# A change to a kernel

A Trainium2 kernel in raw Bass. Each change is traced through the code before it is run; then its result is given, and at the end why.

## The inputs

From the reference program:

~~~python
kernel_name = 'mk_gnn_ffn_d2_gnn_r32_cc86c4'
~~~

The reference program's inputs, by name, type and shape:

~~~text
x: float32 [256, 512]
src: int32 [4352]
dst: int32 [4352]
edge_attr_512: float32 [4352, 512]
L0_gnn_W: float32 [512, 512]
L0_gnn_b: float32 [512]
L0_gnn_diffusion_weights: float32 [4]
L0_ffn_Wr: float32 [512, 4]
L0_ffn_br: float32 [4]
L0_ffn_Wgate: float32 [4, 512, 4]
L0_ffn_bgate: float32 [4, 4]
L0_ffn_W1: float32 [16, 512, 64]
L0_ffn_W3: float32 [16, 512, 64]
L0_ffn_W2: float32 [16, 64, 512]
L1_gnn_path_coeffs: float32 [64]
L1_gnn_path_indices: int32 [64, 3]
L1_ffn_controller: float32 [512, 16, 4]
L1_ffn_f1: float32 [512, 16, 4, 32]
L1_ffn_f2: float32 [16, 4, 32, 512]
~~~

## The kernel

This version passes the check below. Parts that the changes do not touch are left out, as marked.

~~~python
import concourse.bass as bass
from concourse import mybir
from contextlib import ExitStack
def graph_and_experts(nc, x, src, dst, edge, gnn_w, gnn_b, diff_w, wr, br, wgate, bgate,
                      w1, w3, w2, coef, paths, ctrl, f1, f2, out):
    F32, BF16, I32 = mybir.dt.float32, mybir.dt.bfloat16, mybir.dt.int32
    ALU, ACT, AX = mybir.AluOpType, mybir.ActivationFunctionType, mybir.AxisListType
    P = 128
    N, D = x.shape
    H = N // P
    KC = D // P
    E = src.shape[0]
    T = E // P
    NP = coef.shape[0]
    U = 32
    NS = D // U
    G = wr.shape[1]
    EX = wgate.shape[1]
    HC = w2.shape[0] // P
    STEPS = diff_w.shape[0] - 1
    TG = 16
    NG = N // TG
    ES = ctrl.shape[1]
    FC = f2.shape[0] // P
    EQ = ES // FC
    FE = P // EQ
    PH = P // TG
    BLOCKS = [10, 14, 10]
    FIRST = [0, 10, 24]
    KEPT = [5, 5, 4]
    PT = 4
    SB = (NS * U).bit_length() - 1
    PG = 16
    NB = len(BLOCKS)
    QT = -(-T // 4)
    BMAX = max(BLOCKS)
    LATE = FIRST[2]
    SLOTS = 7
    DR = 2
    SPLIT = 5
    assert sum(BLOCKS) == T and STEPS == 3
    with ExitStack() as ctx:
        def sb(name, shape, dt=F32):
            return ctx.enter_context(nc.sbuf_tensor(name, shape, dt))
        def sem(name):
            return ctx.enter_context(nc.semaphore(name))
        psum = ctx.enter_context(nc.psum_tensor("psum", [P, 8 * 512], F32))
        bank = [psum[:, i * 512:(i + 1) * 512] for i in range(8)]
        def path_sums(k):
            return psum[:, bass.ds(k * PT + 4 * 512, PT * U)]
        xs = sb("xs", [P, H, D])
        xn = sb("xn", [P, H, D])
        edges = sb("edges", [P, T, D])
        src_t = sb("src_t", [P, H, T * P], BF16)
        big = sb("big", [P, KC * D + 2 * KC * w1.shape[1] + HC * D + T * N + 2 * T + 3 * NP])
        prod = sb("prod", [P, SLOTS, BMAX, U])
        dst_oh = sb("dst_oh", [P, DR, N])
        xparts = sb("xparts", [P, 3, H, D], BF16)
        ident = sb("ident", [P, P])
        iota_b = sb("iota_b", [P, N], BF16)
        node_id = sb("node_id", [P, H])
        zero_b = sb("zero_b", [P, P], BF16)
        coef_b = sb("coef_b", [P, NP])
        path_w = sb("path_w", [1, NP], I32)
        idx_f = sb("idx_f", [P, 2, T])
        stats = sb("stats", [P, H, 6])
        mv = sb("mv", [P, H, 2])
        rstd = sb("rstd", [P, H])
        root = sb("root", [P, H + 1])
        eps = sb("eps", [P, 1])
        small = prod[:].rearrange("p s t u -> p (s t u)")
        def carve(base, dt_size=4):
            at = [0]
            flat = base
            def take(shape, dt=F32):
                n = 1
                for s in shape:
                    n *= s
                words = n if dt != BF16 else (n + 1) // 2
                v = flat[:, at[0]:at[0] + words]
                at[0] += words
                assert at[0] <= flat.shape[1], (at[0], flat.shape)
                if dt != F32:
                    v = v.bitcast(dt)
                names = "abcd"[:len(shape)]
                if len(shape) > 1:
                    v = v.rearrange(f"p ({' '.join(names)}) -> p {' '.join(names)}",
                                    **{c: s for c, s in zip(names, shape)})
                return v
            return take
        take = carve(big[:, :])
        w_sb = take([KC, D])
        w1_sb = take([KC, w1.shape[1]])
        w3_sb = take([KC, w3.shape[1]])
        w2_sb = take([HC, D])
        src_oh = take([T, N], BF16)
        dst_ohb = take([T, N], BF16)
        idx_i = take([2, T], I32)
        path_i = take([NP, 3], I32)[0:1]
        take = carve(big[:, :])
        x1g = [take([BLOCKS[0], D]), take([BLOCKS[1], D])]
        sum_room = [take([BLOCKS[0], D]), take([BLOCKS[1] - KEPT[1], D])]
        kept_sums = [sum_room[0][:, 0:KEPT[0], :], x1g[1][:, 0:KEPT[1], :], sum_room[0][:, 0:KEPT[2], :]]
        rest_sums = [sum_room[0][:, KEPT[0]:, :], sum_room[1], sum_room[0][:, KEPT[2]:, :]]
        take = carve(x1g[1][:, KEPT[1]:, :].rearrange("p t f -> p (t f)"))
        sum_parts = take([SPLIT, 3, D], BF16)
        dst_split = take([SPLIT, N], BF16)
        late = edges[:, LATE:T, :].rearrange("p t f -> p (t f)")
        take = carve(late)
        xnT = take([KC, N])
        bias_b = take([D])
        eye = take([H, N])
        adj = take([H, N])
        cur = take([H, D])
        cmat = take([H, N])
        link_b = take([H, N], BF16)
        rsum = take([H, 1])
        rinv = take([H, 1])
        w0sum = take([H, 1])
        series, series2 = (xparts[:, k].rearrange("p h d -> p (h d)").bitcast(F32).rearrange("p (h n) -> p h n", h=H)
                           for k in range(2))
        src_bc = carve(small)([T * P], BF16)
        take = carve(late)
        take([KC, N])
        hT = take([HC, N])
        gate = [take([N]), take([N])]
        twT = take([N])
        spread = take([HC * P])
        src_b = take([T], BF16)
        ident_b = take([P], BF16)
        dw_b = take([STEPS + 1])
        route_bias = take([G + EX])
        tw_sb = take([H * EX])
        w_cat = take([KC, G + EX])
        take = carve(edges[:, 0:LATE, :].rearrange("p t f -> p (t f)"))
        f1_sb = take([KC, f1.shape[1]])
        f2_lo = take([6, D])
        ctrl_sb = take([KC, ES])
        f2_hi = carve(late)([FC - 6, D])
        take = carve(big[:, :])
        xnT2 = take([KC, N])
        logit = take([N])
        tie = take([N])
        top = take([NG])
        permT = take([N])
        permT_b = take([N], BF16)
        select = take([FC * P], BF16)
        group_of = take([PH])
        perm_bd = take([H, PH, ES])
        yT = take([KC, ES, NG])
        perm_f = take([FC, N])
        inner = take([FC, NG])
        z = take([FC, N])
        def load_words(engine, words, n):
            regs = [engine.alloc_register(f"{engine.engine.name}_word{i}") for i in range(n, n + PG)]
            engine.load(regs, path_w[0:1, n % NP:n % NP + PG])
            for i, r in enumerate(regs):
                words[n + i] = engine.snap(r, donate=True, min_val=0, max_val=2 ** (3 * SB) - 1)
        def column(words, n, k):
            v = words[n]
            if k:
                v = v // 2 ** (SB * k)
            if k < 2:
                v = v % 2 ** SB
            return nc.s_assert_within(v, 0, (NS - 1) * U,
                                      skip_runtime_bounds_check_because="segment numbers are below the segments")
        def scatter_order(b):
            tiles = [FIRST[b] + i % BLOCKS[b] for i in range(KEPT[b], KEPT[b] + BLOCKS[b])]
            return [(FIRST[b] + i, t) for i, t in enumerate(tiles)]
        def tile_sums(b, t):
            i = t - FIRST[b]
            return kept_sums[b][:, i, :] if i < KEPT[b] else rest_sums[b][:, i - KEPT[b], :]
        def scatter_paths(b):
            n = BLOCKS[b - 1] if b else 0
            return [1 + i * (NP - 4) // n for i in range(n)]
        def gather_paths(b):
            n = BLOCKS[b + 1] if b + 1 < NB else 0
            return [3 + i * (NP - 4) // n for i in range(n)]
        scatter_tile = {n: t for b in range(NB) for n, t in scatter_order(b)}
        split_tiles = [t for _, t in scatter_order(NB - 1)][BLOCKS[NB - 1] - SPLIT:]
        def gather_bank(t):
            return bank[(0, 1, 2, 4, 5, 6, 7, 3)[t % 8]] if t < BLOCKS[0] else bank[0]
        def copied_before(t):
            return (min(t, BLOCKS[0]) + 1) // 2 + max(t - BLOCKS[0], 0)
        def sum_banks(b):
            return [4, 5, 6, 7] + [1] * (KEPT[b] - PT)
        def banks_before(b):
            return sum(len(sum_banks(i)) for i in range(b))
        def perm_bank(j):
            return bank[6 + j % 2] if j < 4 else bank[j - 4]
        def f2_sb(c):
            return f2_lo[:, c, :] if c < 6 else f2_hi[:, c - 6, :]
        x_in, idx_in, w_in, w1_in, w3_in, w2_in = (sem(n) for n in
                                                   ("x_in", "idx_in", "w_in", "w1_in", "w3_in", "w2_in"))
        edge_in = [sem(f"edge_in{b}") for b in range(NB)]
        ctrl_in, f1_in, f2_in, f2b_in, small_in, stored = (sem(n) for n in ("ctrl_in", "f1_in", "f2_in", "f2b_in", "small_in", "stored"))
        bias_in, path_in, packed = sem("bias_in"), sem("path_in"), sem("packed")
        made = sem("made")
        const = sem("const")
        chain = sem("chain")
# ... lines 201 to 205 left out
        cnt_ps, link_ready, sym_ps, adj_ready = (sem(n) for n in ("cnt_ps", "link_ready", "sym_ps", "adj_ready"))
        cmat_ready, s2_ps, s3_ps, series_ready, series2_ready = (
            sem(n) for n in ("cmat_ready", "s2_ps", "s3_ps", "series_ready", "series2_ready"))
        diff_ps, relu_done = sem("diff_ps"), sem("relu_done")
        logit_ps, route_in, exp_done, tw_ready, twT_ps, twT_ready = (
            sem(n) for n in ("logit_ps", "route_in", "exp_done", "tw_ready", "twT_ps", "twT_ready"))
        up_ps, gated, hid, tw_ps, hid_w, down_ps, x2_ready = (
            sem(n) for n in ("up_ps", "gated", "hid", "tw_ps", "hid_w", "down_ps", "x2_ready"))
        part_a, part_r = sem("part_a"), sem("part_r")
        gat_ps, gathered, gathered_odd = sem("gat_ps"), sem("gathered"), sem("gathered_odd")
# ... lines 216 to 223 left out
        pf_ps, pf_ready, in_ps, in_low, in_high, z_ready, res_ps, fin = (
            sem(n) for n in ("pf_ps", "pf_ready", "in_ps", "in_low", "in_high", "z_ready", "res_ps", "fin"))
        sel_ready = sem("sel_ready")
        neg_ready, dist_made = sem("neg_ready"), sem("dist_made")
        block = ctx.enter_context(nc.Block())
        def halves(ap):
            return ap.rearrange("(h p) f -> p h f", p=P)
        def rows(ap):
            return ap.rearrange("(c p) n -> p c n", p=P)
        edge_v = edge.rearrange("(p t) f -> p t f", p=P)
        @block.sync
        def _(sp):
            sp.dma_start(idx_i[:, 0], src.rearrange("(p t) -> p t", p=P)).then_inc(idx_in, 16)
            sp.dma_start(idx_i[:, 1], dst.rearrange("(p t) -> p t", p=P)).then_inc(idx_in, 16)
            sp.dma_start(xs[:], halves(x)).then_inc(x_in, 16)
            sp.dma_start(bias_b, gnn_b.rearrange("(o n) -> o n", o=1).broadcast_to([P, D])).then_inc(bias_in, 16)
            sp.dma_start(dw_b, diff_w.rearrange("(o n) -> o n", o=1).broadcast_to([P, STEPS + 1])).then_inc(bias_in, 16)
            sp.dma_start(w_sb, rows(gnn_w)).then_inc(w_in, 16)
            sp.dma_start(w1_sb, rows(w1)).then_inc(w1_in, 16)
            sp.dma_start(w3_sb, rows(w3)).then_inc(w3_in, 16)
            sp.dma_start(w2_sb, rows(w2)).then_inc(w2_in, 16)
            for b in range(NB - 1):
                t = FIRST[b]
                sp.dma_start(edges[:, t:t + BLOCKS[b], :], edge_v[:, t:t + BLOCKS[b], :]).then_inc(edge_in[b], 16)
            sp.wait_ge(x2_ready, H)
            sp.dma_start(edges[:, LATE:T, :], edge_v[:, LATE:T, :]).then_inc(edge_in[NB - 1], 16)
            sp.wait_ge(mults, NP * (NB - 1))
            sp.dma_start(ctrl_sb, rows(ctrl)).then_inc(ctrl_in, 16)
            sp.dma_start(f1_sb, rows(f1)).then_inc(f1_in, 16)
            sp.dma_start(f2_lo, rows(f2)[:, 0:6, :]).then_inc(f2_in, 16)
            sp.wait_ge(mults, NP * NB)
            sp.dma_start(f2_hi, rows(f2)[:, 6:FC, :]).then_inc(f2b_in, 16)
            for h in range(H):
                sp.wait_ge(fin, h + 1)
                sp.dma_start(halves(out)[:, h, :], xs[:, h, :]).then_inc(stored, 16)
            sp.wait_ge(stored, 16 * H)
        @block.gpsimd
        def _(pool):
            def eye_of(ap, base, made_at):
                pool.wait_ge(made, made_at)
                return nc.gpsimd.affine_select(out=ap, in_=ap, compare_op=ALU.not_equal, fill=1.0, base=base,
                                               pattern=[[-1, ap.shape[-1]]], channel_multiplier=1)
            nc.gpsimd.memset(ident[:], 0.0).then_inc(made, 1)
            nc.gpsimd.memset(ident_b, 0.0).then_inc(made, 1)
            nc.gpsimd.memset(eye, 0.0).then_inc(made, 1)
            nc.gpsimd.memset(zero_b[:], 0.0).then_inc(const, 1)
            nc.gpsimd.iota(iota_b[:], pattern=[[1, N]], base=0, channel_multiplier=0,
                           allow_small_or_imprecise_dtypes=True).then_inc(const, 1)
            nc.gpsimd.iota(node_id[:], pattern=[[P, H]], base=0, channel_multiplier=1,
                           allow_small_or_imprecise_dtypes=True).then_inc(const, 1)
            nc.gpsimd.memset(eps[:], 1e-5).then_inc(const, 1)
            eye_of(ident[:], 0, 1).then_inc(const, 1)
            eye_of(ident_b, 0, 2).then_inc(const, 1)
            for h in range(H):
                eye_of(eye[:, h, :], P * h, 3).then_inc(const, 1)
            pool.wait_ge(xn_ready, 2 * H)
            nc.gpsimd.memset(spread[0:EX, :], 0.0).then_inc(made, 1)
            pool.wait_ge(made, 4)
            sp_v = spread[0:EX, :].rearrange("k (e j) -> k e j", e=EX)
            nc.gpsimd.affine_select(out=sp_v, in_=sp_v, compare_op=ALU.not_equal, fill=1.0, base=0,
                                    pattern=[[-1, EX], [0, HC * P // EX]], channel_multiplier=1).then_inc(sel_ready, 1)
            def clear(b):
                if b == 0:
                    pool.wait_ge(x2_ready, H)
                if b >= 2:
                    pool.wait_ge(scattered, FIRST[b - 1])
                nc.gpsimd.memset(rest_sums[b], 0.0).then_inc(cleared, 1)
            clear(0)
            clear(1)
            for b in range(NB):
                if b + 2 < NB:
                    clear(b + 2)
            pool.wait_ge(x3_ready, H)
            nc.gpsimd.memset(select[0:ES, :], 0.0).then_inc(made, 1)
            nc.gpsimd.memset(group_of, 1.0).then_inc(made, 1)
            nc.gpsimd.iota(tie[0:ES, :].rearrange("p (g t) -> p g t", t=TG), pattern=[[0, NG], [1, TG]], base=0,
                           channel_multiplier=0, allow_small_or_imprecise_dtypes=True).then_inc(sel_ready, 1)
            pool.wait_ge(made, 6)
            nc.gpsimd.affine_select(out=group_of, in_=group_of, compare_op=ALU.is_ge, fill=0.0, base=0,
                                    pattern=[[-TG, PH]], channel_multiplier=1).then_inc(made, 1)
            pool.wait_ge(made, 7)
            nc.gpsimd.affine_select(out=group_of, in_=group_of, compare_op=ALU.is_ge, fill=0.0, base=TG - 1,
                                    pattern=[[TG, PH]], channel_multiplier=-1).then_inc(sel_ready, 1)
            se_v = select[0:ES, :].rearrange("k (e j) -> k e j", e=ES)
            nc.gpsimd.affine_select(out=se_v, in_=se_v, compare_op=ALU.not_equal, fill=1.0, base=0,
                                    pattern=[[-1, ES], [0, FE]], channel_multiplier=1).then_inc(sel_ready, 1)
        @block.scalar
        def _(act):
            act.dma_start(route_bias[:, 0:G], br.rearrange("(o n) -> o n", o=1).broadcast_to([P, G])).then_inc(small_in, 16)
            act.dma_start(route_bias[:, G:], bgate.rearrange("(o n) -> o n", o=1).broadcast_to([P, EX])).then_inc(small_in, 16)
            act.dma_start(w_cat[:, :, 0:G], rows(wr)).then_inc(small_in, 16)
            act.dma_start(w_cat[:, :, G:], rows(wgate)).then_inc(small_in, 16)
            act.dma_start(coef_b[:], coef.rearrange("(o n) -> o n", o=1).broadcast_to([P, NP])).then_inc(small_in, 16)
            act.dma_start(path_i, paths.rearrange("(o n) k -> o n k", o=1)).then_inc(path_in, 16)
            def root_of_variance(n, h):
                act.wait_ge(var_ready, H * n + h + 1)
                nc.scalar.activation(root[:, h:h + 1], mv[:, h, 1:2], ACT.Sqrt, bias=eps[:]).then_inc(root_ready, 1)
            def copy_xnT(stage, to):
                act.wait_ge(xnT_ps, 2 * stage + 1)
                nc.scalar.activation(to[:, 0:2, :].rearrange("p c n -> p (c n)"), bank[0], ACT.Copy)\
                    .then_inc(xnT_ready, 1)
            act.wait_ge(const, 4)
            def copy_broadcast(lo, hi):
                for q in range(lo, hi):
                    n = min(4, T - 4 * q) * P
                    act.wait_ge(bc_ps, q + 1)
                    nc.scalar.activation(src_bc[:, q * 512:q * 512 + n], bank[6 + q % 2][:, 0:n], ACT.Copy)\
                        .then_inc(bc_copied, 1)
            nc.scalar.activation(root[:, H:H + 1], eps[:], ACT.Sqrt)
            copy_broadcast(0, 3)
            for h in range(H):
                root_of_variance(0, h)
            copy_broadcast(3, QT)
            copy_xnT(0, xnT)
            act.wait_ge(xnT_ps, 2)
            nc.scalar.activation(xnT[:, 2:4, :].rearrange("p c n -> p (c n)"), bank[1], ACT.Copy).then_inc(xnT_ready, 1)
            act.wait_ge(xnT_ready, 2)
            for h in range(H):
                act.wait_ge(diff_ps, h + 1)
                nc.scalar.activation(xn[:, h, :], bank[6 + h], ACT.Relu, scale=rinv[:, h, :]).then_inc(relu_done, 1)
            for h in range(H):
                root_of_variance(1, h)
            copy_xnT(1, xnT)
            act.wait_ge(route_in, 1)
            nc.scalar.activation(small[:, 0:40], small[:, 0:40], ACT.Exp).then_inc(exp_done, 1)
            for c in range(HC):
                act.wait_ge(up_ps, c + 1)
                if c >= 2:
                    act.wait_ge(hid, c - 1)
# ... lines 353 to 360 left out
            def copy_gathered(t):
                b = 0 if t < FIRST[1] else 1 if t < FIRST[2] else 2
                act.wait_ge(gat_ps, t + 1)
                if b >= 2 and t == FIRST[b]:
                    act.wait_ge(mults, NP * (b - 1))
                nc.scalar.activation(x1g[b % 2][:, t - FIRST[b], :], gather_bank(t), ACT.Copy).then_inc(gathered, 1)
            dists = [0]
            def make_one_hot(to, t, done):
                nc.scalar.activation(to, iota_b[:], ACT.Abs, bias=idx_f[:, 0, t:t + 1]).then_inc(dist_made, 1)
                dists[0] += 1
                act.wait_ge(dist_made, dists[0])
                nc.scalar.activation(to, to, ACT.Relu, scale=-1.0, bias=1.0).then_inc(done, 1)
            def one_hot(n):
                if n >= DR:
                    act.wait_ge(scattered, n - DR + 1)
                make_one_hot(dst_oh[:, n % DR, :], scatter_tile[n], dst_made)
# ... lines 377 to 381 left out
            for b in range(NB):
# ... lines 383 to 393 left out
                for i, q in enumerate(sum_banks(b)):
                    act.wait_ge(block_ps, banks_before(b) + i + 1)
                    if i < PT:
                        nc.scalar.activation(
                            kept_sums[b][:, 0:PT, i * P:(i + 1) * P].rearrange("p t (k u) -> p k t u", u=U),
                            bank[q].rearrange("p (k t u) -> p k t u", t=PT, u=U), ACT.Copy).then_inc(block_out, 1)
                    else:
                        nc.scalar.activation(kept_sums[b][:, i, :], bank[q], ACT.Copy).then_inc(block_out, 1)
            act.wait_ge(sums, NP * NB)
# ... lines 403 to 415 left out
            def copy_perm(lo, hi):
                for j in range(lo, hi):
                    act.wait_ge(pf_ps, j + 1)
                    nc.scalar.activation(perm_f[:, 2 * j:2 * j + 2, :].rearrange("p c n -> p (c n)"), perm_bank(j),
                                         ACT.Copy).then_inc(pf_ready, 1)
# ... lines 421 to 436 left out
        def _(dve):
            links = [0]
            lns = [0]
            def link(ins):
                links[0] += 1
                ins.then_inc(chain, 1)
                dve.wait_ge(chain, links[0])
            def variance(h):
                link(nc.vector.bn_stats(out=stats[:, h, :], in_=xs[:, h, :]))
                nc.vector.bn_aggr(out=mv[:, h, :], in_=stats[:, h, :]).then_inc(var_ready, 1)
            def normalise(h):
                lns[0] += 1
                dve.wait_ge(root_ready, lns[0])
                link(nc.vector.reciprocal(rstd[:, h:h + 1], root[:, h:h + 1]))
                nc.vector.tensor_scalar(xn[:, h, :], xs[:, h, :], mv[:, h, 0:1], rstd[:, h:h + 1],
                                        ALU.subtract, ALU.mult).then_inc(xn_ready, 1)
            def copy_xnT(stage, to):
                dve.wait_ge(xnT_ps, 2 * stage + 2)
                nc.vector.tensor_copy(to[:, 2:4, :].rearrange("p c n -> p (c n)"), bank[1]).then_inc(xnT_ready, 1)
            def one_hots(lo, hi):
                for t in range(lo, hi):
                    nc.vector.tensor_scalar(src_oh[:, t, :], iota_b[:], idx_f[:, 0, t:t + 1], None, ALU.is_equal)\
                        .then_inc(onehot, 1)
                    nc.vector.tensor_scalar(dst_ohb[:, t, :], iota_b[:], idx_f[:, 1, t:t + 1], None, ALU.is_equal)\
                        .then_inc(onehot, 1)
# ... lines 462 to 485 left out
            def src_one_hots(lo, hi):
                for q in range(lo, hi):
                    n = min(4, T - 4 * q) * P
                    dve.wait_ge(bc_copied, q + 1)
                    for h in range(H):
                        nc.vector.tensor_scalar(src_t[:, h, q * 512:q * 512 + n], src_bc[:, q * 512:q * 512 + n],
                                                node_id[:, h:h + 1], None, ALU.is_equal).then_inc(src_made, 1)
# ... lines 493 to 535 left out
            R = H * (1 + G)
            sm = [0]
            def room(n):
                v = small[:, sm[0]:sm[0] + n]
                sm[0] += n
                return v
# ... lines 542 to 544 left out
            link(nc.vector.tensor_tensor(prob.rearrange("p (h k) -> p h k", h=H),
                                         bank[6][:, 0:R * G].rearrange("p (h k) -> p h k", h=H),
                                         route_bias.rearrange("p (o k) -> p o k", o=1).broadcast_to([P, H, G + EX]), ALU.add))
            mx = room(R).rearrange("p (r o) -> p r o", o=1)
            link(nc.vector.tensor_reduce(mx, p2, AX.X, ALU.max))
            nc.vector.tensor_tensor(p2, p2, mx.broadcast_to([P, R, G]), ALU.subtract).then_inc(route_in, 1)
            dve.wait_ge(exp_done, 1)
            link(nc.vector.tensor_reduce(mx, p2, AX.X, ALU.add))
            link(nc.vector.reciprocal(mx, mx))
            link(nc.vector.tensor_tensor(p2, p2, mx.broadcast_to([P, R, G]), ALU.mult))
            def pairs():
                return room(R * G * G).rearrange("p (r i j) -> p r i j", i=G, j=G)
            gt, eq = pairs(), pairs()
            low = room(G * G).rearrange("p (i j) -> p i j", j=G)
            for i in range(G):
                for j in range(G):
                    last = nc.vector.memset(low[:, i, j:j + 1], 1.0 if j < i else 0.0)
            link(last)
            pj = p2.rearrange("p r (o k) -> p r o k", o=1).broadcast_to([P, R, G, G])
            pi = p2.rearrange("p r (k o) -> p r k o", o=1).broadcast_to([P, R, G, G])
            link(nc.vector.tensor_tensor(gt, pj, pi, ALU.is_gt))
            link(nc.vector.tensor_tensor(eq, pj, pi, ALU.is_equal))
            link(nc.vector.tensor_tensor(
                eq.rearrange("p r i j -> p r (i j)"), eq.rearrange("p r i j -> p r (i j)"),
                low.rearrange("p (o i) j -> p o (i j)", o=1).broadcast_to([P, R, G * G]), ALU.mult))
            link(nc.vector.tensor_tensor(gt, gt, eq, ALU.add))
            rank = room(R * G).rearrange("p (r k) -> p r k", k=G)
            link(nc.vector.tensor_reduce(rank.rearrange("p r (k o) -> p r k o", o=1), gt, AX.X, ALU.add))
            first, second = (room(R * G).rearrange("p (r k) -> p r k", k=G) for _ in range(2))
            s1, s2, keep = (room(R).rearrange("p (r o) -> p r o", o=1) for _ in range(3))
            link(nc.vector.scalar_tensor_tensor(out=first, in0=rank, scalar=0.0, in1=p2, op0=ALU.is_equal, op1=ALU.mult))
            link(nc.vector.scalar_tensor_tensor(out=second, in0=rank, scalar=1.0, in1=p2, op0=ALU.is_equal, op1=ALU.mult))
            link(nc.vector.tensor_reduce(s1, first, AX.X, ALU.add))
            link(nc.vector.tensor_reduce(s2, second, AX.X, ALU.add))
            link(nc.vector.tensor_tensor(keep, s1, s2, ALU.add))
            link(nc.vector.tensor_scalar(keep, keep, 0.9, None, ALU.is_le))
            link(nc.vector.tensor_tensor(s2, s2, keep, ALU.mult))
            link(nc.vector.tensor_tensor(second, second, keep.broadcast_to([P, R, G]), ALU.mult))
            link(nc.vector.tensor_tensor(first, first, second, ALU.add))
            link(nc.vector.scalar_tensor_tensor(out=s1, in0=s1, scalar=1e-9, in1=s2, op0=ALU.add, op1=ALU.add))
            link(nc.vector.reciprocal(s1, s1))
            link(nc.vector.tensor_tensor(first, first, s1.broadcast_to([P, R, G]), ALU.mult))
            tw = tw_sb.rearrange("p (h g k) -> p h g k", h=H, g=G)
            fh = first.rearrange("p (h r) k -> p h r k", h=H)
            for h in range(H):
                nc.vector.scalar_tensor_tensor(
                    out=tw[:, h], in0=fh[:, h, 0, :].rearrange("p (k o) -> p k o", o=1).broadcast_to([P, G, G]),
                    scalar=float(G) ** -0.5, in1=fh[:, h, 1:, :], op0=ALU.mult, op1=ALU.mult).then_inc(tw_ready, 1)
            def hidden(c):
                dve.wait_ge(gated, c + 1)
                nc.vector.tensor_tensor(hT[:, c, :], gate[c % 2], bank[2 + c % 4][:, N:2 * N], ALU.mult).then_inc(hid, 1)
            for c in range(HC):
                if c == 2:
                    dve.wait_ge(twT_ps, 1)
                    nc.vector.tensor_copy(twT[0:EX, :], bank[7][0:EX, 0:N]).then_inc(twT_ready, 1)
                hidden(c)
                for j in {5: (0,), 6: (1,), 7: (2, 3)}.get(c, ()):
                    dve.wait_ge(tw_ps, j + 1)
                    dve.wait_ge(hid, 2 * j + 2)
                    v = hT[:, 2 * j:2 * j + 2, :].rearrange("p c n -> p (c n)")
                    nc.vector.tensor_tensor(v, v, bank[(0, 1, 6, 7)[j]], ALU.mult).then_inc(hid_w, 1)
            for h in range(H):
                dve.wait_ge(down_ps, h + 1)
                nc.vector.tensor_tensor(xs[:, h, :], xs[:, h, :], bank[2 + h], ALU.add).then_inc(x2_ready, 1)
                dve.wait_ge(x2_ready, h + 1)
                variance(h)
                normalise(h)
                for k in range(2):
                    dve.wait_ge(part_a, 2 * h + k + 1)
                    dve.wait_ge(xn_ready, 2 * H + h + 1)
                    if k:
                        dve.wait_ge(part_r, 2 * h + 1)
                    nc.vector.tensor_tensor((xn, xparts[:, 2])[k][:, h, :], xn[:, h, :], xparts[:, k, h, :], ALU.subtract)\
                        .then_inc(part_r, 1)
            words = {}
            load_words(dve, words, 0)
            for t in range(1, BLOCKS[0], 2):
                dve.wait_ge(gat_ps, t + 1)
                nc.vector.tensor_copy(x1g[0][:, t, :], gather_bank(t)).then_inc(gathered_odd, 1)
            dve.wait_ge(gathered_odd, BLOCKS[0] // 2)
            for b in range(NB):
                tiles, p0 = BLOCKS[b], NP * b
                xg, es = x1g[b % 2], rest_sums[b]
                dve.wait_ge(gathered, copied_before(FIRST[b] + tiles))
                dve.wait_ge(edge_in[b], 16)
                dve.wait_ge(cleared, b + 1)
                def multiply(p):
                    i1, i2 = column(words, p0 + p, 0), column(words, p0 + p, 1)
                    if p0 + p >= SLOTS:
                        dve.wait_ge(psums, p0 + p + 1 - SLOTS)
                    nc.vector.scalar_tensor_tensor(
                        out=prod[:, (p0 + p) % SLOTS, 0:tiles], in0=xg[:, 0:tiles, bass.ds(i1, U)], scalar=coef_b[:, p:p + 1],
                        in1=edges[:, FIRST[b]:FIRST[b] + tiles, bass.ds(i2, U)],
                        op0=ALU.mult, op1=ALU.mult).then_inc(mults, 1)
                def add(p):
                    to = column(words, p0 + p, 2)
                    if p == 0:
                        dve.wait_ge(mults, p0 + p + 1)
                    if p0 + p:
                        dve.wait_ge(sums, p0 + p)
                    v = es[:, :, bass.ds(to, U)]
                    nc.vector.tensor_tensor(v, v, prod[:, (p0 + p) % SLOTS, KEPT[b]:tiles], ALU.add).then_inc(sums, 1)
                multiply(0)
                for p in range(NP):
                    if p + 1 < NP:
# ... lines 650 to 670 left out
            copy_xnT(2, xnT2)
            dve.wait_ge(sel_ready, 4)
            dve.wait_ge(lg_ps, 1)
            link(nc.vector.scalar_tensor_tensor(out=logit[0:ES, :], in0=tie[0:ES, :], scalar=1e-6 / (TG - 1),
# ... lines 675 to 710 left out
        def _(pe):
            mm = nc.tensor.matmul
            def keep_warm(to, n):
                for _ in range(n):
                    mm(to[:, 0:N], zero_b[:], iota_b[:], start=True, stop=True)
            def transpose_xn(stage):
                for h in range(H):
                    if stage:
                        keep_warm(bank[5], ((34, 6), (18, 12))[stage - 1][h])
                    pe.wait_ge(xn_ready, H * (stage if stage < 2 else 3) + h + 1)
                    for kc in range(KC):
                        last = nc.tensor.transpose(bank[kc // 2][:, (kc % 2) * N + h * P:(kc % 2) * N + (h + 1) * P],
# ... lines 723 to 730 left out
            def broadcast(q):
                if q >= 2:
                    pe.wait_ge(bc_copied, q - 1)
                for t in range(4 * q, min(4 * q + 4, T)):
                    last = mm(bank[6 + q % 2][:, (t % 4) * P:(t % 4 + 1) * P], src_b[:, t:t + 1].broadcast_to([P, P]),
                              ident_b, start=True, stop=True)
                last.then_inc(bc_ps, 1)
            def count(lo, hi):
                for t in range(lo, hi):
                    pe.wait_ge(onehot, 2 * (t + 1))
                    for h in range(H):
                        last = mm(bank[4 + h][:, 0:N], src_oh[:, t, h * P:(h + 1) * P], dst_ohb[:, t, :],
                                  start=t == 0, stop=t == T - 1)
                if hi == T:
                    last.then_inc(cnt_ps, 1)
# ... lines 746 to 753 left out
            def project(h):
                for kc in range(KC):
                    last = mm(bank[2 + h], xnT[:, kc, h * P:(h + 1) * P], w_sb[:, kc, :], start=kc == 0, stop=kc == KC - 1)
                last.then_inc(h_ps, 1)
            def square(to, left, right, done, ready):
                for h in range(H):
                    for c in range(H):
                        pe.wait_ge(ready, c + 1)
                        last = mm(to[:, h * N:(h + 1) * N], left[:, c, h * P:(h + 1) * P], right[:, c, :],
                                  start=c == 0, stop=c == H - 1)
                last.then_inc(done, 1)
            count(T // 4, T // 2)
            project(0)
            count(T // 2, T)
            pe.wait_ge(link_ready, H)
            for h in range(H):
                for c in range(H):
                    o = bank[0][:, h * N + c * P:h * N + (c + 1) * P]
                    mm(o, ident_b, link_b[:, h, c * P:(c + 1) * P], start=True, stop=False)
                    last = mm(o, link_b[:, c, h * P:(h + 1) * P], ident_b, start=False, stop=True)
            last.then_inc(sym_ps, 1)
            project(1)
            square(bank[1], adj, cmat, s2_ps, cmat_ready)
            square(bank[4], cmat, series2, s3_ps, series2_ready)
            pe.wait_ge(h_ready, H)
            pe.wait_ge(bc_copied, QT)
            for h in range(H):
                for c in range(H):
                    pe.wait_ge(series_ready, c + 1)
                    last = mm(bank[6 + h], series[:, c, h * P:(h + 1) * P], cur[:, c, :], start=c == 0, stop=c == H - 1)
                last.then_inc(diff_ps, 1)
            transpose_xn(1)
            pe.wait_ge(small_in, 16 * 5)
            for h in range(H):
                for kc in range(KC):
                    last = mm(bank[6][:, h * (G + EX):(h + 1) * (G + EX)], xnT[:, kc, h * P:(h + 1) * P], w_cat[:, kc, :],
                              start=kc == 0, stop=kc == KC - 1)
            last.then_inc(logit_ps, 1)
            pe.wait_ge(w1_in, 16)
            pe.wait_ge(w3_in, 16)
            for c in range(HC):
                if c >= 4:
                    pe.wait_ge(hid, c - 3)
                for n, w in enumerate((w1_sb, w3_sb)):
                    for kc in range(KC):
                        last = mm(bank[2 + c % 4][:, n * N:(n + 1) * N], w[:, kc, c * P:(c + 1) * P], xnT[:, kc, :],
                                  start=kc == 0, stop=kc == KC - 1)
                last.then_inc(up_ps, 1)
                if c == 4:
                    pe.wait_ge(tw_ready, H)
                    for h in range(H):
                        last = nc.tensor.transpose(bank[7][0:EX, h * P:(h + 1) * P], tw_sb[:, h * EX:(h + 1) * EX], ident[:])
                    last.then_inc(twT_ps, 1)
                for j in {5: (0,), 6: (1, 2), 7: (3,)}.get(c, ()):
                    pe.wait_ge(twT_ready, 1)
                    pe.wait_ge(sel_ready, 1)
                    for i in (2 * j, 2 * j + 1):
                        last = mm(bank[(0, 1, 6, 7)[j]][:, (i % 2) * N:(i % 2 + 1) * N], spread[0:EX, i * P:(i + 1) * P],
                                  twT[0:EX, :], start=True, stop=True)
                    last.then_inc(tw_ps, 1)
            pe.wait_ge(w2_in, 16)
            for h in range(H):
                for c in range(HC):
                    if h == 0 and c % 2 == 0:
                        pe.wait_ge(hid_w, c // 2 + 1)
                    last = mm(bank[2 + h], hT[:, c, h * P:(h + 1) * P], w2_sb[:, c, :], start=c == 0, stop=c == HC - 1)
                last.then_inc(down_ps, 1)
            def gather_part(t, h, k):
                last = mm(gather_bank(t), src_t[:, h, t * P:(t + 1) * P], xparts[:, k, h, :],
                          start=h == 0 and k == 0, stop=h == H - 1 and k == 2)
                if h == H - 1 and k == 2:
                    last.then_inc(gat_ps, 1)
            def gather(t):
                if t >= BLOCKS[0] or t % 2 == 0:
                    pe.wait_ge(gathered, copied_before(t) if t >= BLOCKS[0] else copied_before(t - 7))
                else:
                    pe.wait_ge(gathered_odd, (t - 7) // 2)
                for h in range(H):
                    for k in range(3):
                        gather_part(t, h, k)
            def scatter(b, n, t):
                if t == FIRST[b]:
                    pe.wait_ge(block_out, banks_before(b + 1))
                pe.wait_ge(dst_made, n + 1)
                for h in range(H):
                    last = mm(bank[2 + h], dst_oh[:, n % DR, h * P:(h + 1) * P], tile_sums(b, t), start=n == 0, stop=False)
                last.then_inc(scattered, 1)
            def scatter_split(i):
                pe.wait_ge(dst_split_made, i + 1)
                pe.wait_ge(lo_done, i + 1)
                for h in range(H):
                    for k in range(3):
                        last = mm(bank[2 + h], dst_split[:, i, h * P:(h + 1) * P], sum_parts[:, i, k, :],
                                  start=False, stop=i == SPLIT - 1 and k == 2)
                    if i == SPLIT - 1:
                        last.then_inc(half_done, 1)
            pe.wait_ge(src_made, 2 * QT)
            pe.wait_ge(part_a, 2)
            pe.wait_ge(part_r, 2)
            pe.wait_ge(x2_ready, 1)
            for t in range(8):
                if t == 7:
                    pe.wait_ge(x2_ready, H)
                for k in range(3):
                    gather_part(t, 0, k)
            for k in range(3):
                pe.wait_ge((part_a, part_a, part_r)[k], (3, 4, 4)[k])
                for t in range(8):
# ... lines 862 to 867 left out
            for b in range(NB):
                gathers = list(range(FIRST[b + 1], FIRST[b + 1] + BLOCKS[b + 1])) if b + 1 < NB else []
                scatters = scatter_order(b - 1) if b else []
                scatter_at, gather_at = scatter_paths(b), gather_paths(b)
                if b:
                    pe.wait_ge(block_out, banks_before(b))
                    pe.wait_ge(sums, NP * b)
                else:
                    pe.wait_ge(gathered, copied_before(BLOCKS[0]))
                    pe.wait_ge(gathered_odd, BLOCKS[0] // 2)
                for q in sum_banks(b):
                    mm(bank[q], zero_b[:], src_t[:, 0, 0:512], start=True, stop=False)
                for p in range(NP):
                    to = column(words, NP * b + p, 2)
                    pe.wait_ge(mults, NP * b + p + 1)
                    slot = (NP * b + p) % SLOTS
                    last = mm(path_sums(to), ident[:], prod[:, slot, 0:PT].rearrange("p t u -> p (t u)"),
                              start=False, stop=False, skip_group_check=True)
                    if KEPT[b] > PT:
                        last = mm(psum[:, bass.ds(to + 512, U)], ident[:], prod[:, slot, PT, :],
                                  start=False, stop=False, skip_group_check=True)
                    last.then_inc(psums, 1)
                    if p in scatter_at:
# ... lines 891 to 895 left out
                for q in sum_banks(b):
                    mm(bank[q], zero_b[:], src_t[:, 0, 0:512], start=False, stop=True).then_inc(block_ps, 1)
            pe.wait_ge(sums, NP * NB)
            for n, t in scatter_order(NB - 1)[:BLOCKS[NB - 1] - SPLIT]:
# ... lines 900 to 904 left out
            for kc in range(KC):
                last = mm(bank[4][0:ES, 0:N], ctrl_sb[:, kc, :], xnT2[:, kc, :], start=kc == 0, stop=kc == KC - 1)
            last.then_inc(lg_ps, 1)
            keep_warm(bank[7], 18)
# ... lines 909 to 912 left out
            def spread_perm(lo, hi):
                for j in range(lo, hi):
                    if j in (2, 3):
                        pe.wait_ge(pf_ready, j - 1)
                    for c in (2 * j, 2 * j + 1):
                        last = mm(perm_bank(j)[:, (c % 2) * N:(c % 2 + 1) * N], select[0:ES, c * P:(c + 1) * P],
                                  permT_b[0:ES, :], start=True, stop=True)
                    last.then_inc(pf_ps, 1)
            spread_perm(0, 2)
            keep_warm(bank[3], 4)
            pe.wait_ge(bd_ready, H)
            for i in range(2 * KC):
                if i >= 4:
                    pe.wait_ge((y_even, y_odd)[i % 2], (i - 4) // 2 + 1)
                mm(bank[i % 4], xn[:, i % 2, (i // 2) * P:(i // 2 + 1) * P], perm_bd[:, i % 2].rearrange("p g e -> p (g e)"),
                   start=True, stop=True).then_inc(y_ps, 1)
            spread_perm(2, 4)
            pe.wait_ge(y_even, KC)
            pe.wait_ge(y_odd, KC)
            pe.wait_ge(f1_in, 16)
            for c in range(FC):
                for kc in range(KC):
                    last = mm(bank[4 + c // 8][:, (c % 8) * EQ * NG:(c % 8 + 1) * EQ * NG], f1_sb[:, kc, c * P:(c + 1) * P],
                              yT[:, kc, c * EQ:(c + 1) * EQ, :].rearrange("p e g -> p (e g)"), start=kc == 0, stop=kc == KC - 1)
                if c % 8 == 7:
# ... lines 938 to 943 left out
            for h in range(H):
                for c in range(FC):
                    if h == 0 and c % 2 == 0:
                        pe.wait_ge(z_ready, c // 2 + 1)
                    last = mm(bank[6 + h], z[:, c, h * P:(h + 1) * P], f2_sb(c), start=c == 0, stop=c == FC - 1)
                last.then_inc(res_ps, 1)
def kernel(**inputs):
# ... lines 951 to 954 left out
    E, D, HID = a["L0_ffn_W1"].shape
# ... lines 956 to 966 left out
    args = [nc.dram_tensor(f"in_{k}", v.shape, mybir.dt.from_np(v.dtype), kind="ExternalInput").ap()
            for k, v in arrays.items()]
    out = nc.dram_tensor("out", a["x"].shape, mybir.dt.float32, kind="ExternalOutput").ap()
# ... lines 970 to 973 left out
~~~

## The check

Each version is built for the chip and then run in the instruction-level simulator with its race detector on. The run must end, and the outputs must be finite and agree with the reference within bounds. A version can fail by a data race, a semaphore race, a deadlock, NaN or inf, wrong values, a read of memory that it has not written, or a refusal by the build. The simulator fills memory that was never written with NaN and refuses most reads of bytes that still belong to an earlier tile.

## Change 1, to the kernel above

~~~diff
--- before.py
+++ after.py
@@ -25,6 +25,9 @@
     EQ = ES // FC
     FE = P // EQ
     PH = P // TG
+    ROWQ = 4
+    RQ = P // ROWQ
+    EQX = EX // ROWQ
     BLOCKS = [10, 14, 10]
     FIRST = [0, 10, 24]
     KEPT = [5, 5, 4]
@@ -125,7 +128,7 @@
         hT = take([HC, N])
         gate = [take([N]), take([N])]
         twT = take([N])
-        spread = take([HC * P])
+        spread = take([HC * P])[:, 0:EQX * (HC * P // EX)].rearrange("p (e n) -> p e n", e=EQX)
         src_b = take([T], BF16)
         ident_b = take([P], BF16)
         dw_b = take([STEPS + 1])
@@ -277,11 +280,12 @@
             for h in range(H):
                 eye_of(eye[:, h, :], P * h, 3).then_inc(const, 1)
             pool.wait_ge(xn_ready, 2 * H)
-            nc.gpsimd.memset(spread[0:EX, :], 0.0).then_inc(made, 1)
-            pool.wait_ge(made, 4)
-            sp_v = spread[0:EX, :].rearrange("k (e j) -> k e j", e=EX)
-            nc.gpsimd.affine_select(out=sp_v, in_=sp_v, compare_op=ALU.not_equal, fill=1.0, base=0,
-                                    pattern=[[-1, EX], [0, HC * P // EX]], channel_multiplier=1).then_inc(sel_ready, 1)
+            nc.gpsimd.memset(spread, 0.0).then_inc(made, 1)
+            for j in range(ROWQ):
+                pool.wait_ge(made, 4 + j)
+                nc.gpsimd.affine_select(out=spread, in_=spread, compare_op=ALU.not_equal, fill=1.0, base=-j * (RQ + EQX),
+                                        pattern=[[-1, EQX], [0, HC * P // EX]], channel_multiplier=1)\
+                    .then_inc(sel_ready if j == ROWQ - 1 else made, 1)
             def clear(b):
                 if b == 0:
                     pool.wait_ge(x2_ready, H)
@@ -298,10 +302,10 @@
             nc.gpsimd.memset(group_of, 1.0).then_inc(made, 1)
             nc.gpsimd.iota(tie[0:ES, :].rearrange("p (g t) -> p g t", t=TG), pattern=[[0, NG], [1, TG]], base=0,
                            channel_multiplier=0, allow_small_or_imprecise_dtypes=True).then_inc(sel_ready, 1)
-            pool.wait_ge(made, 6)
+            pool.wait_ge(made, 6 + ROWQ - 1)
             nc.gpsimd.affine_select(out=group_of, in_=group_of, compare_op=ALU.is_ge, fill=0.0, base=0,
                                     pattern=[[-TG, PH]], channel_multiplier=1).then_inc(made, 1)
-            pool.wait_ge(made, 7)
+            pool.wait_ge(made, 7 + ROWQ - 1)
             nc.gpsimd.affine_select(out=group_of, in_=group_of, compare_op=ALU.is_ge, fill=0.0, base=TG - 1,
                                     pattern=[[TG, PH]], channel_multiplier=-1).then_inc(sel_ready, 1)
             se_v = select[0:ES, :].rearrange("k (e j) -> k e j", e=ES)
@@ -596,9 +600,10 @@
             for c in range(HC):
                 if c == 2:
                     dve.wait_ge(twT_ps, 1)
-                    nc.vector.tensor_copy(twT[0:EX, :], bank[7][0:EX, 0:N]).then_inc(twT_ready, 1)
+                    for j in range(ROWQ):
+                        nc.vector.tensor_copy(twT[j * RQ:j * RQ + EX, :], bank[7][0:EX, 0:N]).then_inc(twT_ready, 1)
                 hidden(c)
-                for j in {5: (0,), 6: (1,), 7: (2, 3)}.get(c, ()):
+                for j in {5: (0, 1, 2), 7: (3,)}.get(c, ()):
                     dve.wait_ge(tw_ps, j + 1)
                     dve.wait_ge(hid, 2 * j + 2)
                     v = hT[:, 2 * j:2 * j + 2, :].rearrange("p c n -> p (c n)")
@@ -804,13 +809,16 @@
                     for h in range(H):
                         last = nc.tensor.transpose(bank[7][0:EX, h * P:(h + 1) * P], tw_sb[:, h * EX:(h + 1) * EX], ident[:])
                     last.then_inc(twT_ps, 1)
-                for j in {5: (0,), 6: (1, 2), 7: (3,)}.get(c, ()):
-                    pe.wait_ge(twT_ready, 1)
+                if c == 5:
+                    pe.wait_ge(twT_ready, ROWQ)
                     pe.wait_ge(sel_ready, 1)
-                    for i in (2 * j, 2 * j + 1):
-                        last = mm(bank[(0, 1, 6, 7)[j]][:, (i % 2) * N:(i % 2 + 1) * N], spread[0:EX, i * P:(i + 1) * P],
-                                  twT[0:EX, :], start=True, stop=True)
-                    last.then_inc(tw_ps, 1)
+                    for i in range(HC // ROWQ):
+                        for j in range(ROWQ):
+                            last = mm(bank[(0, 1, 6, 7)[j]][:, i * N:(i + 1) * N],
+                                      spread[j * RQ:j * RQ + EX, 2 * i:2 * i + 2, :].rearrange("k e n -> k (e n)"),
+                                      twT[j * RQ:j * RQ + EX, :], start=True, stop=True)
+                            if i == HC // ROWQ - 1:
+                                last.then_inc(tw_ps, 1)
             pe.wait_ge(w2_in, 16)
             for h in range(H):
                 for c in range(HC):
~~~

### Trace

1. The hunks in order.
 - New constants ROWQ, RQ and EQX.
 - `spread` becomes a view of shape [P, EQX, HC*P/EX] over the front of the same carved room.
 - Pool: one memset over all 128 partitions, then ROWQ selects. Semaphores `made` and `sel_ready`.
 - Pool: two later `made` waits move up by ROWQ - 1.
 - DVE: four copies of bank 7 into `twT` at partitions 0, 32, 64, 96. Semaphore `twT_ready`. The weighting of `hT` moves from chunks 5, 6, 7 to chunks 5 and 7.
 - PE: all eight spreading matmuls move to c == 5, with operands at partitions 32j. Banks 0, 1, 6, 7; semaphore `tw_ps`.

2. Sizes. `small[:, 0:40]` holds R*G elements with R = H*(1+G). With H = 2 this gives G = 4, and `tw_sb` is viewed with g and k both of size G, so EX = 16. The views `series` over `xparts` need H*D*2/4 = H*N, so D = 2N. `bank[0]` takes two chunks of N columns, so N = 256, D = 512 and KC = 4. The four banks with two chunks each give HC = 8. Then RQ = 32, EQX = 4, HC*P/EX = 64, and `spread` is [128, 4, 64], which is 256 words of the 1024 taken. The carve offsets after it do not move, because `take([HC * P])` still takes 1024.

3. Does the select place the ones correctly? It keeps where `-36j + p - e` differs from 0 and fills 1.0 where p = 36j + e.
 - j = 0: p = 0..3, columns e = 0..3.
 - j = 1: p = 36..39, which are rows 4..7 of the quadrant starting at 32.
 - j = 3: p = 108..111, rows 12..15 of the quadrant at 96.
 So in quadrant j, row 4j + e selects expert 4j + e. The PE slice `spread[j * RQ:j * RQ + EX, 2 * i:2 * i + 2, :]` takes experts 4j+2i and 4j+2i+1, 64 columns each, which is hidden chunk 2j + i. The old code put chunks 2j and 2j+1 into bank (0,1,6,7)[j] at half i % 2. The new half is i, so the placement is identical. For j = 3, i = 1: experts 14 and 15, chunk 7, bank 7, columns 256..511.

4. The `made` count. Three memsets give 3 and the spread memset gives 4. Select j = 0 waits 4 and raises to 5; j = 1 waits 5 and raises to 6; j = 2 waits 6 and raises to 7; j = 3 waits 7 and raises `sel_ready`. Each wait needs every increment issued before it, so no other mix can meet it. The `select` and `group_of` memsets give 8 and 9, and the wait is 6 + 3 = 9. The first group select gives 10, and the wait is 7 + 3 = 10. `sel_ready` still totals 4, which suits `dve.wait_ge(sel_ready, 4)`. Its first increment comes after all four selects, since j = 3 waited on the other three.

5. Does the memset over 128 partitions hit live data? In the second carve of `late`: xnT 0..1024, hT to 3072, gate to 3584, twT 3584..3840, spread now 3840..4096. In the first carve: bias_b to 1536, eye to 2048, adj to 2560, cur to 3584, cmat 3584..4096. So both `twT` and `spread` lie over `cmat`, now on rows that they did not touch before. Pool waits `xn_ready` at 2*H = 4, the second normalisation's end. The printed consumer of `cmat` is PE, `square(bank[1], adj, cmat, ...)` and `square(bank[4], cmat, series2, ...)`, both ahead of the diffusion matmuls on PE. `diff_ps` leads to the ReLU and, through DVE lines partly left out, to stage 1 of `xn_ready`. The old `spread[0:EX]` wrote the same columns under this wait, and matmul operands read all partitions, so the order that protects rows 0..15 protects the rest. The `twT` copies come later still, after `twT_ps`.

6. Who writes before PE reads? `twT[j*32 : j*32+16]` is written by copy j, and PE waits for `twT_ready` at ROWQ = 4, so all four have landed. The rows of `spread` are zeroed by the memset. Rows 16..31 of each quadrant of `twT` stay unwritten but are outside the operands' 16 rows. After this use, the edge DMA over `late` waits `x2_ready` at H, which follows `down_ps`, `hid_w` and `tw_ps`.

7. Operand legality. Both matmul operands start at 0, 32, 64 or 96 with K = 16. The Trainium skill's TensorE page permits these as row tiles, and the output starts at partition 0 with 128 columns of stationary data. The DVE copies have one PSUM input at quadrant 0 and an fp32 SBUF output at a quadrant start, so no pair of SBUF inputs exists.

8. Row tiles and banks. The PSUM page warns that different row tiles may not write one bank at the same time. Sequence: i = 0 writes banks 0, 1, 6, 7 from row tiles 0, 1, 2, 3; i = 1 repeats it. Each bank belongs to exactly one row tile. The neighbouring up projections at c = 5 and c = 6 use banks 3 and 4. Within a bank, the second `start=True` clears only bits, and nothing accumulates.

9. Are banks 1, 6 and 7 free earlier, at c = 5? Bank 7 held the transposes; its four DVE reads are complete at `twT_ready` 4. Bank 6 held the logits, read by DVE long before `tw_ready`, which PE waited for at c == 4. Banks 0 and 1 held the stage 1 transposes, which the printed copies drain into `xnT`; the up projections already consume `xnT`. The exact wait inside the partly shown section is left out, but bank 0 was already written at c = 5, and the stage 1 copy of bank 1 on DVE precedes `tw_ready` in DVE's queue.

10. `tw_ps` and progress. Only i = 1 increments, in the order j = 0, 1, 2, 3, and the TensorE page says matmuls complete in program order, so value j + 1 means bank j is full with both halves. DVE at c = 5 has issued hidden(5), so `hid` reaches 6; the loop asks for 2, 4, 6. At c = 7 it asks for 8, which is available. `hid_w` still rises to 4 in order.
 A cycle? PE at c = 5 waits `hid` 2, then `twT_ready` 4. DVE makes the copies at c = 2, before hidden(2), needing `twT_ps` from PE at c = 4, which needs `hid` 1. PE then issues the spreading without DVE's help, and DVE at c = 5 gets `tw_ps` 3. PE at c = 6 and 7 needs `hid` 3 and 4, already given.

11. Weighing. No fault survives. The riskiest new access is PE reading `twT` and `spread` at rows 32 and above; `pe.wait_ge(twT_ready, ROWQ)` and `pe.wait_ge(sel_ready, 1)` close it, with one row tile per bank removing the PSUM hazard. The forecast is that the version passes; the remaining doubt is a builder rule on row tiles.

Verdict before the run: it passes the check (chance of passing: 85 in 100).

### Result

The version passed the check. It also gave the right result on a Trainium2 chip.

## Why change 1 passed

A near version failed with a data race:

~~~text
RaceCondition: Single-core race (core 0)
WRITE(edges) without proper synchronization with prior op WRITE(edges) that updates small_in to 16, but this WRITE only waited on small_in >= 0. The prior op is SDMA packets on HWDGE queue of Activation (qActDynamicHW) engines 0,1,2,3,4,5,6,7,8,9,10,11,12,13,14,15 (#0 on engine 0).
Prior Instruction I-137 : ACT DMACopy out=[dt.float32@edges_set+16469:[[17408, 128], [1, 4]]] in=[dt.float32@in_br_set:[[0, 128], [1, 4]]] queue=qActDynamicHW mode=Copy oob_is_err=True cce_op=AluOpType.bypass single_packet=False ant_dge_precooked=True  update:S[small_in]+=16
[cut]
~~~

From that version to this one:

~~~diff
--- before.py
+++ after.py
@@ -129,5 +129,5 @@
         gate = [take([N]), take([N])]
         twT = take([N])
-        spread = take([EQX, HC * P // EX])
+        spread = take([HC * P])[:, 0:EQX * (HC * P // EX)].rearrange("p (e n) -> p e n", e=EQX)
         src_b = take([T], BF16)
         ident_b = take([P], BF16)
~~~

The riskiest place is the carve of `late`, where `spread` now needs only EQX * 64 = 256 words. Two of the carves of that room matter here. In the first, `cmat` ends at word 4096, `link_b` fills 4096 to 4352, and `w0sum` ends at 4358. In the second, `spread` starts at 3840.

The line `take([HC * P])[:, 0:EQX * (HC * P // EX)]` still takes 1024 words, so `src_b` starts at 4864, `route_bias` at 4949, and `w_cat` ends at 5081 of 5120. The early loads of the second carve therefore land beyond every tensor of the first.

The near version's `take([EQX, HC * P // EX])` takes 256. Then `src_b` starts at 4096, `ident_b` ends at 4177, `dw_b` at 4181, and `route_bias` starts there. The message's address, 16469, is LATE's 12288 plus 4181: the load of `br` falls inside `link_b`. The second write is cut off; it is likely the writing of `link_b`, which has no reason to wait for `small_in`. The rule, from the message, is that a write over a DMA's destination must wait for that DMA; the padding removes the overlap instead.

The moved matmuls hold too: each bank gets one row tile, and `pe.wait_ge(twT_ready, ROWQ)` covers all four copies.

The trace in hindsight. The forecast was right. Step 2 decided it, saying the later offsets "do not move, because `take([HC * P])` still takes 1024". It did not say what a smaller take would hit: step 5 lists the first carve only to `cmat` at 4096 and omits `link_b`, and step 11 calls the row reads the riskiest access.

Step 10's "needs `hid` 3 and 4, already given" holds in DVE's order, where hidden(5) precedes the `tw_ps` waits, but is loose for PE, whose own waits have not secured those values. At c == 5 the waits secure `hid` 2 and `twT_ready` 4; hidden(2) and hidden(3) are issued after the copies. They do not depend on the spreading, so no cycle follows.

Steps 5 and 9 lean on left-out lines for the ReLU's path to `xn_ready` and the stage 1 copy of bank 1. The pass settles the doubt about a builder rule on row tiles.

To carry over. When a tensor shrinks inside a carved room that is laid over an earlier carve, recompute the offset of every later tensor and check which early DMA destinations move onto live data. Keeping the old size in the take leaves them where they were.
